# A change to a kernel

A Trainium2 kernel in Tile for eight cores. Each change is traced through the code before it is run; then its result is given, and at the end why.

## The inputs

From the reference program:

~~~python
kernel_name = 'mk_decoder_preln_d1_seqx_r2_ff607e'
~~~

The reference program's inputs, by name, type and shape, before any split over the cores:

~~~text
x: bfloat16 [16, 256, 512]
ctx_1024: bfloat16 [16, 256, 512]
L0_attn_W_in: bfloat16 [2048, 512]
L0_attn_conv_w: bfloat16 [1024, 4]
L0_attn_conv_b: bfloat16 [1024]
L0_attn_W_xproj: bfloat16 [33, 1024]
L0_attn_A_log: bfloat16 [16]
L0_attn_D_param: bfloat16 [1024]
L0_attn_W_out: bfloat16 [512, 1024]
L0_xattn_Wq: bfloat16 [512, 512]
L0_xattn_bq: bfloat16 [512]
L0_xattn_Wk: bfloat16 [512, 512]
L0_xattn_bk: bfloat16 [512]
L0_xattn_Wv: bfloat16 [512, 512]
L0_xattn_bv: bfloat16 [512]
L0_xattn_Wo: bfloat16 [512, 512]
L0_xattn_bo: bfloat16 [512]
L0_ffn_Wr: bfloat16 [512, 8]
L0_ffn_br: bfloat16 [8]
L0_ffn_W1: bfloat16 [8, 512, 2048]
L0_ffn_b1: bfloat16 [8, 2048]
L0_ffn_W2: bfloat16 [8, 2048, 512]
L0_ffn_b2: bfloat16 [8, 512]
~~~

## The kernel

This version passes the check below. Parts that the changes do not touch are left out, as marked.

~~~python
import concourse.bass as bass
import concourse.tile as tile
from concourse import mybir
from concourse.libnrt import PhysicalAddress, get_dma_mask_from_physical, logical_to_physical_core_id
from concourse.masks import make_identity
ALL = ("core_a", "core_b", "hbm")
F32 = mybir.dt.float32
BF = mybir.dt.bfloat16
I32 = mybir.dt.int32
U32 = mybir.dt.uint32
OP = mybir.AluOpType
AF = mybir.ActivationFunctionType
X = mybir.AxisListType.X
# ... lines 14 to 25 left out
def kernel(tc, ins, outs):
    nc = tc.nc
    V, S, G, T = nc.vector, nc.scalar, nc.gpsimd, nc.tensor
    out = outs[0]
    cnt = [0]
    def evac(o, i):
        cnt[0] += 1
        if cnt[0] % 2:
# ... lines 34 to 39 stand in the diff
        sh[axis] = n
        return a.broadcast_to(sh)
    main = tc.sbuf_pool(name="main", bufs=1)
    dram = tc.tile_pool(name="dram", bufs=1, space=bass.MemoryType.DRAM)
    with main as mp, dram as dp:
        midp = tc.sbuf_pool(name="mid", bufs=1)
        mid = midp.__enter__()
        ident = mp.tile([128, 128], BF, name="ident")
        make_identity(nc, ident[:])
        ones = mp.tile([1, 512], BF, name="ones")
        G.memset(ones[:], 1.0)
        ones128 = mp.tile([128, 128], BF, name="ones128")
        G.memset(ones128[:], 1.0)
        zer = mid.tile([128, 2048], BF, name="zer")
# ... lines 54 to 60 stand in the diff
        G.memset(bmask[:], 1.0)
        G.affine_select(out=bmask[:], in_=bmask[:], pattern=[[-16, 8], [0, 32]], compare_op=OP.is_ge, fill=0.0,
                        base=0, channel_multiplier=1)
        G.affine_select(out=bmask[:], in_=bmask[:], pattern=[[16, 8], [0, 32]], compare_op=OP.is_ge, fill=0.0,
                        base=15, channel_multiplier=-1)
        sel = mid.tile([128, 8, 32], F32, name="sel")
        G.memset(sel[:], 0.0)
        G.tensor_copy(out=sel[:, :, 15:16], in_=bmask[:, :, 0:1])
        cmask = mid.tile([128, 2, 256], F32, name="cmask")
        G.memset(cmask[:], 1.0)
        G.affine_select(out=cmask[:], in_=cmask[:], pattern=[[-128, 2], [1, 256]], compare_op=OP.is_ge, fill=0.0,
                        base=0, channel_multiplier=-1)
        iota8 = mp.tile([128, 8], F32, name="iota8")
        G.iota(iota8[:], pattern=[[1, 8]], base=0, channel_multiplier=0, allow_small_or_imprecise_dtypes=True)
        iotab = mp.tile([128, 128], BF, name="iotab")
        G.iota(iotab[:], pattern=[[1, 128]], base=1, channel_multiplier=0, allow_small_or_imprecise_dtypes=True)
        iota16 = mid.tile([128, 16], F32, name="iota16")
        G.iota(iota16[:], pattern=[[1, 16]], base=1, channel_multiplier=0, allow_small_or_imprecise_dtypes=True)
        steps = mp.tile([128, 4, 16], F32, name="steps")
        for it in range(4):
            G.tensor_scalar(out=steps[:, it, :], in0=iota16[:], scalar1=16.0 ** -(it + 1), scalar2=None, op0=OP.mult)
        thr6 = mp.tile([128, 6], F32, name="thr6")
        G.iota(thr6[:], pattern=[[128, 6]], base=1, channel_multiplier=0, allow_small_or_imprecise_dtypes=True)
        G.memset(thr6[:, 5:6], float(CAP + 1))
        vals = mp.tile([128, 32, 4], F32, name="vals")
# ... lines 86 to 95 stand in the diff
        bqk = mid.tile([128, 2, 4], BF, name="bqk")
        bvo = mid.tile([1, 2, 512], BF, name="bvo")
        Wr = mp.tile([128, 4, 8], BF, name="Wr")
        br = mp.tile([1, 8], BF, name="br")
        WA = mid.tile([128, 8, 1536], BF, name="WA")
# ... lines 101 to 104 left out
        def wt_all(w, k):
            h, o = (k // 4, 1024 + (k % 4) * 128) if w == "out" else (k // 2, OFF[w] + (k % 2) * 128)
            return WA[:].rearrange("p (m h) f -> p m h f", h=2)[:, :, h, o:o + 128]
        def m4(ps):
            return ps.rearrange("p (m q) -> p m q", m=4)
        x1 = mid.tile([128, 4, 512], F32, name="x1")
# ... lines 111 to 115 left out
        bad = mp.tile([128, 4], F32, name="bad")
        recs = mid.tile([128, 8, 8], F32, name="recs")
        mhalf = mp.tile([128, 2], F32, name="mhalf")
        G.memset(mhalf[:], -0.5)
        G.memset(vaug[:, :, :, 32:33], 1.0)
# ... lines 121 to 133 stand in the diff
            for i, j in enumerate(js):
                V.tensor_scalar(out=dst[:, j, :], in0=src[:, j, :], scalar1=mv[:, i, 0:1], scalar2=rs[:, i:i + 1], op0=OP.subtract, op1=OP.mult)
        def act_T(dstT, src, ps, tiles=range(4), eng=None):
            for j in tiles:
                tp = ps.tile([128, 4, 128], BF, name="tp")
                for k in range(4):
                    T.transpose(out=tp[:, k, :], in_=src[:, j, k * 128:(k + 1) * 128], identity=ident[:])
                dst = dstT[:, :, j * 128:(j + 1) * 128]
                if eng is S:
                    S.copy(out=dst, in_=tp[:])
                elif eng is V:
                    V.tensor_copy(out=dst, in_=tp[:])
                else:
                    evac(dst, tp[:])
        with tc.sbuf_pool(name="pa", bufs=1) as pa, tc.psum_pool(name="psT", bufs=3) as psT, tc.psum_pool(name="psM", bufs=5) as psM:
            def load(o, i):
                nc.sync.dma_start(out=o, in_=i)
            ctr = pa.tile([128, 4, 512], BF, name="ctr")
            cw = pa.tile([128, 8, 4], BF, name="cw")
            cbb = pa.tile([128, 8], BF, name="cbb")
            Db = pa.tile([128, 8], BF, name="Db")
            alb = pa.tile([128, 1], BF, name="alb")
            Wxr = pa.tile([33, 1024], BF, name="Wxr")
            wnr = pa.tile([128, 2, 512], BF, name="wnr")
            war = pa.tile([128, 4, 256], BF, name="war")
            wor = pa.tile([128, 512], BF, name="wor")
            with nc.allow_non_contiguous_dma(reason="small"):
                load(wnr[:], ins["L0_attn_W_in"][:, :].rearrange("(u p) d -> p u d", p=128))
                load(xs[:], ins["x"][:, :, :].rearrange("b t d -> (b t) d").rearrange("(j p) d -> p j d", p=128))
                for i, w in enumerate("kvqo"):
                    load(war[:, i, :], ins["L0_xattn_W" + w][:, :])
                load(wor[:], ins["L0_attn_W_out"][:, :])
                load(ctr[:], ins["ctx_1024"][:, :, :].rearrange("b t d -> (b t) d").rearrange("(i p) d -> p i d", p=128))
                load(cw[:], ins["L0_attn_conv_w"][:, :].rearrange("(c p) k -> p c k", p=128))
                load(bqk[:, 1, :], ins["L0_xattn_bk"][:].rearrange("(c p) -> p c", p=128))
                load(cbb[:], ins["L0_attn_conv_b"][:].rearrange("(c p) -> p c", p=128))
                load(Wxr[:], ins["L0_attn_W_xproj"][:, :])
                for i in range(8):
                    load(alb[16 * i:16 * i + 16, :], ins["L0_attn_A_log"][:].rearrange("(s o) -> s o", o=1))
                load(Db[:], ins["L0_attn_D_param"][:].rearrange("(c p) -> p c", p=128))
                load(bvo[:, 0, :], ins["L0_xattn_bv"][:].rearrange("(o d) -> o d", o=1))
                load(bqk[:, 0, :], ins["L0_xattn_bq"][:].rearrange("(c p) -> p c", p=128))
                load(bvo[:, 1, :], ins["L0_xattn_bo"][:].rearrange("(o d) -> o d", o=1))
                load(Wr[:], ins["L0_ffn_Wr"][:, :].rearrange("(k p) e -> p k e", p=128))
                load(br[:], ins["L0_ffn_br"][:].rearrange("(o d) -> o d", o=1))
                load(b1[:], ins["L0_ffn_b1"][0].rearrange("(c p) -> p c", p=128))
                load(b2[:], ins["L0_ffn_b2"][:, :])
            WinT = pa.tile([128, 8, 4, 256], BF, name="WinT")
            wnm = pa.tile([128, 1024], BF, name="wnm")
            wam = pa.tile([128, 1536], BF, name="wam")
            with tc.high_priority():
                tp = psT.tile([128, 8, 128], BF, name="tp")
# ... lines 186 to 192 stand in the diff
                        T.transpose(out=tp[:, 2 * i + k, :], in_=war[:, i, k * 128:(k + 1) * 128], identity=ident[:])
                V.tensor_copy(out=wam[:, 0:1024], in_=tp[:].rearrange("p a q -> p (a q)"))
                tp = psT.tile([128, 8, 128], BF, name="tp")
                for k in range(4):
                    T.transpose(out=tp[:, k, :], in_=wor[:, k * 128:(k + 1) * 128], identity=ident[:])
                V.tensor_copy(out=wam[:, 1024:1536], in_=tp[:, 0:4, :].rearrange("p a q -> p (a q)"))
            with tc.collective(replica_groups=GROUPS, shared_outs=[WinT[:], WA[:]], sems=2) as cl:
                n1 = cl.remote_dma_broadcast_einops(WinT[:].rearrange("p r k o -> p r (k o)"), wnm[:], remote_sem=cl.sems[0], repeat="R p f -> S p R f")
                n2 = cl.remote_dma_broadcast_einops(WA[:], wam[:], remote_sem=cl.sems[1], repeat="R p f -> S p R f")
                cl.wait_inc(cl.sems[0], n1, acquire=[WinT[:]])
# ... lines 203 to 219 stand in the diff
                        continue
                    if c < 4:
                        S.mul(diag[:, c, k, :], ident[:], cwf[:, c, k:k + 1])
                    else:
                        G.tensor_scalar(out=diag[:, c, k, :], in0=ident[:], scalar1=cwf[:, c, k:k + 1], scalar2=None, op0=OP.mult)
            G.memset(zer[:], 0.0)
# ... lines 226 to 232 stand in the diff
            S.activation(out=Ac[:], in_=alb[:], func=AF.Exp)
            V.tensor_scalar(out=Ac[:], in0=Ac[:], scalar1=-1.0, scalar2=None, op0=OP.mult)
            V.tensor_scalar(out=bad[:, 2:3], in0=Ac[:], scalar1=-25.0, scalar2=None, op0=OP.is_ge)
            xp = pa.tile([128, 8, 2, 260], BF, name="xp")
            V.memset(xp[:, :, :, 0:4], 0.0)
            sz = mid.tile([128, 8, 512], BF, name="sz")
            xc = pa.tile([128, 8, 512], BF, name="xc")
            xd = mid.tile([128, 8, 512], BF, name="xd")
            xct = mid.tile([128, 4, 1024], BF, name="xct")
            mxc = mid.tile([128, 10], F32, name="mxc")
            mxj = mid.tile([128, 512], BF, name="Lm")
            cacc = [pa.tile([128, 512], F32, name=f"cacc{i}") for i in range(2)]
            def conv(c):
                if c in DVE_CONV:
                    ps2 = cacc[c // 2 % 2]
                    av = ps2[:].rearrange("p (b t) -> p b t", b=2)
                    V.tensor_scalar(out=av, in0=xp[:, c, :, 1:257], scalar1=cwf[:, c, 0:1], scalar2=None, op0=OP.mult)
                    for k in range(1, 4):
                        V.scalar_tensor_tensor(out=av, in0=xp[:, c, :, 1 + k:257 + k], scalar=cwf[:, c, k:k + 1], in1=av, op0=OP.mult, op1=OP.add)
                else:
                    ps2 = psM.tile([128, 512], F32, name="mm")
                    for k in range(4):
                        T.matmul(ps2[:].rearrange("p (b t) -> p b t", b=2), lhsT=diag[:, c, k, :], rhs=xp[:, c, :, 1 + k:257 + k],
                                 start=k == 0, stop=k == 3)
# ... lines 257 to 268 stand in the diff
                S.activation(out=sz[:, c, :], in_=ps[:], func=AF.Silu)
                conv(c)
            tpx = psT.tile([128, 8, 64], BF, name="tp")
            for c in range(8):
# ... lines 273 to 287 stand in the diff
            dt = pa.tile([128, 512], F32, name="dt")
            la = mid.tile([128, 512], F32, name="la")
            Bb = mid.tile([128, 512], F32, name="Bb")
            an = pa.tile([128, 2], F32, name="an")
            tmp = pa.tile([128, 512], F32, name="tmp")
            cum = pa.tile([128, 512], F32, name="cum")
            eL = pa.tile([128, 512], F32, name="eL")
# ... lines 295 to 301 stand in the diff
                S.activation(out=dt[:], in_=dt[:], func=AF.Exp)
# ... lines 303 to 328 stand in the diff
                    T.matmul(m4(ps[:]), lhsT=ctT[:, k, m * 128:(m + 1) * 128], rhs=wt_all("v", k), start=k == 0, stop=False)
                T.matmul(ps[:], lhsT=ones[:, 0:128], rhs=bvo[:, 0, :], start=False, stop=True)
                S.copy(out=vaug[:, m, :, 0:32], in_=ps[:].rearrange("p (h d) -> p h d", d=32))
        with tc.sbuf_pool(name="late", bufs=1, side="right") as lp:
            W1 = lp.tile([128, 4, 2048], BF, name="W1")
# ... lines 334 to 338 left out
            G.memset(xg[:], 0.0)
# ... lines 340 to 344 left out
            nc.sync.dma_start(out=W1[:], in_=ins["L0_ffn_W1"][0].rearrange("(k p) h -> p k h", p=128))
            nc.sync.dma_start(out=W2[:], in_=ins["L0_ffn_W2"][0].rearrange("(k p) h -> p k h", p=128))
            with tc.sbuf_pool(name="pb", bufs=1) as pb, tc.sbuf_pool(name="pe", bufs=4) as pe, \
                    tc.psum_pool(name="psS", bufs=2) as psS, tc.psum_pool(name="psO", bufs=1) as psO, \
                    tc.psum_pool(name="psM2", bufs=2) as psM, tc.psum_pool(name="psT2", bufs=1) as psT:
                cc = pb.tile([128, 4, 512], BF, name="cc")
                ccT = pb.tile([128, 4, 512], BF, name="ccT")
# ... lines 352 to 355 left out
                V.tensor_scalar(out=bqf[:], in0=bqk[:, 0, :], scalar1=isq, scalar2=None, op0=OP.mult)
                def scan_y(b):
                    bs = halves[b]
                    for kt in range(2):
                        ps = psM.tile([128, 512], F32, name="mm")
                        T.matmul(ps[:, 0:256], lhsT=Rm[:, b * 256 + kt * 128:b * 256 + kt * 128 + 128], rhs=Lm[:, bs], start=True, stop=True)
                        V.tensor_tensor(out=MT[:, b, kt, :], in0=ps[:, 0:256], in1=cmask[:, kt, :], op=OP.mult)
                    for c2 in range(4):
                        ps = psM.tile([128, 512], F32, name="mm")
                        for q in range(2):
                            c = 2 * c2 + q
                            T.matmul(ps[:, q * 256:q * 256 + 256], lhsT=xct[:, 2 * b, c * 128:(c + 1) * 128], rhs=MT[:, b, 0, :], start=True, stop=False)
                            T.matmul(ps[:, q * 256 + 128:q * 256 + 256], lhsT=xct[:, 2 * b + 1, c * 128:(c + 1) * 128], rhs=MT[:, b, 1, 128:256], start=False, stop=True)
# ... lines 369 to 389 stand in the diff
                    V.tensor_scalar(out=bad[:, 1:2], in0=bad[:, 1:2], scalar1=mxc[:, 9:10], scalar2=98.0, op0=OP.mult, op1=OP.is_le)
                def k_proj(m):
                    ps = psM.tile([128, 512], F32, name="mm")
                    for k in range(4):
                        T.matmul(ps[:], lhsT=wt("k", k, m), rhs=ctT[:, k, :], start=k == 0, stop=k == 3)
                    S.activation(out=kT[:, m, :], in_=ps[:], func=AF.Identity, bias=bkf[:, m:m + 1])
                def q_proj(b):
                    act_T(x1nT, x1n, psT, tiles=(2 * b, 2 * b + 1), eng=S)
                    for m2 in range(2):
                        ps = psM.tile([128, 512], F32, name="mm")
                        for q in range(2):
                            m = 2 * m2 + q
                            for k in range(4):
                                T.matmul(ps[:, q * 256:q * 256 + 256], lhsT=wt("q", k, m), rhs=x1nT[:, k, halves[b]], start=k == 0, stop=k == 3)
                            V.tensor_scalar(out=qT[:, m, halves[b]], in0=ps[:, q * 256:q * 256 + 256], scalar1=isq, scalar2=bqf[:, m:m + 1], op0=OP.mult, op1=OP.add)
                def wo(j):
                    act_T(ccT, cc, psT, tiles=(j,), eng=V)
                    ps = psM.tile([128, 512], F32, name="mm")
                    for m in range(4):
                        T.matmul(m4(ps[:]), lhsT=ccT[:, m, j * 128:(j + 1) * 128], rhs=wt_all("o", m), start=m == 0, stop=False)
                    T.matmul(ps[:], lhsT=ones[:, 0:128], rhs=bvo[:, 1, :], start=False, stop=True)
# ... lines 411 to 437 stand in the diff
                    V.tensor_copy(out=lg[:, j, :], in_=ps[:, 0:8])
                    V.max(out=mx[:, j, :], in_=lg[:, j, :])
                    V.max_index(out=mi[:, j, :], in_max=mx[:, j, :], in_values=lg[:, j, :])
                def attention(b, fill):
                    def scores(n):
                        hg, rp = n // 2, n % 2
                        sc = psS.tile([128, 2, 512], F32, name="sc")
                        for kt in range(2):
                            for ri in range(2):
                                r = rp * 2 + ri
                                T.matmul(sc[:, ri, kt * 256:kt * 256 + 256],
                                         lhsT=kT[32 * r:32 * r + 32, hg, b * 256 + kt * 128:b * 256 + kt * 128 + 128],
                                         rhs=qT[32 * r:32 * r + 32, hg, halves[b]], start=True, stop=True)
                        ex = pe.tile([128, 2, 512], BF, name="ex")
                        S.activation(out=ex[:], in_=sc[:], func=AF.Exp)
                        return ex
                    ex = scores(0)
                    po = None
                    for n in range(8):
                        nxt = scores(n + 1) if n < 7 else None
                        for f in fill.get(n, ()):
                            f()
                        hg, rp = n // 2, n % 2
                        if rp == 0:
                            po = psO.tile([128, 2, 4, 33], F32, name="po")
                        for ri in range(2):
                            for qt in range(2):
                                for kt in range(2):
                                    T.matmul(po[:, qt, rp * 2 + ri, :], lhsT=ex[:, ri, kt * 256 + qt * 128:kt * 256 + qt * 128 + 128],
                                             rhs=vaug[:, 2 * b + kt, n * 2 + ri, :], start=kt == 0, stop=kt == 1)
                        ex = nxt
                        if rp == 1:
                            rec = recs[:, 4 * b + hg, :].rearrange("p (q h) -> p q h", q=2)
                            V.reciprocal(out=rec, in_=po[:, :, :, 32])
# ... lines 472 to 479 stand in the diff
                    xch = fb.tile([128, 2, 8, 128], BF, name="xch")
                    pr = fb.tile([128, 3, 2, 16, 16], F32, name="pr")
                    for t in range(256):
                        if t % 128 == 0:
                            for b in range(2):
                                for c0 in (0, 4):
                                    tp = psT.tile([128, 4, 128], BF, name="tp")
                                    for c in range(4):
                                        T.transpose(out=tp[:, c, :], in_=xct[:, 2 * b + t // 128, (c0 + c) * 128:(c0 + c + 1) * 128], identity=ident[:])
                                    V.tensor_copy(out=xch[:, b, c0:c0 + 4, :], in_=tp[:])
                        if t % 16 == 0:
                            with nc.allow_non_contiguous_dma(reason="16 tokens of a state"):
                                for w in range(3):
                                    for b in range(2):
                                        nc.sync.dma_start(out=pr[:, w, b], in_=bc(pdr[w, :, b * 256 + t:b * 256 + t + 16], 0, 128))
                            S.activation(out=pr[:, 0], in_=pr[:, 0], func=AF.Exp)
                        a_, b_, c_ = (bc(pr[:, w, :, :, t % 16], 2, 8) for w in range(3))
                        V.tensor_tensor(out=H[:], in0=H[:], in1=a_, op=OP.mult)
                        V.tensor_tensor(out=h2[:], in0=bc(xch[:, :, :, t % 128], 3, 16), in1=b_, op=OP.mult)
                        V.tensor_tensor(out=H[:], in0=H[:], in1=h2[:], op=OP.add)
                        V.tensor_scalar(out=H[:], in0=H[:], scalar1=-100.0, scalar2=100.0, op0=OP.max, op1=OP.min)
                        V.tensor_tensor(out=h2[:], in0=H[:], in1=c_, op=OP.mult)
                        with nc.allow_low_precision(reason="y feeds a bf16 matmul"):
                            V.tensor_reduce(out=y2[:, :, :].rearrange("p c (b t) -> p b c t", b=2)[:, :, :, t], in_=h2[:], axis=X, op=OP.add)
                    for c in range(8):
                        V.tensor_tensor(out=y2[:, c, :], in0=y2[:, c, :], in1=sz[:, c, :], op=OP.mult)
                        V.tensor_tensor(out=y2[:, c, :], in0=y2[:, c, :], in1=xd[:, c, :], op=OP.add)
                def attention_exact(b, fb):
                    for n in range(16):
                        hg, r = n // 4, n % 4
                        for qt in range(2):
                            q0 = b * 256 + qt * 128
                            sc = psS.tile([128, 2, 512], F32, name="sc")
                            T.matmul(sc[:, 0, 0:256], lhsT=qT[32 * r:32 * r + 32, hg, q0:q0 + 128], rhs=kT[32 * r:32 * r + 32, hg, halves[b]], start=True, stop=True)
                            nm = fb.tile([128, 1], F32, name="nm")
                            V.tensor_reduce(out=nm[:], in_=sc[:, 0, 0:256], axis=X, op=OP.max)
                            V.tensor_scalar(out=nm[:], in0=nm[:], scalar1=-1.0, scalar2=None, op0=OP.mult)
                            P = fb.tile([128, 256], BF, name="P")
                            S.activation(out=P[:], in_=sc[:, 0, 0:256], func=AF.Exp, bias=nm[:, 0:1])
                            tp = psT.tile([128, 4, 128], BF, name="tp")
                            for kt in range(2):
                                T.transpose(out=tp[:, kt, :], in_=P[:, kt * 128:kt * 128 + 128], identity=ident[:])
                            PT = fb.tile([128, 2, 128], BF, name="PT")
                            V.tensor_copy(out=PT[:], in_=tp[:, 0:2, :])
                            po = psO.tile([128, 2, 4, 33], F32, name="po")
                            for kt in range(2):
                                T.matmul(po[:, 0, 0, :], lhsT=PT[:, kt, :], rhs=vaug[:, 2 * b + kt, n, :], start=kt == 0, stop=kt == 1)
                            V.reciprocal(out=nm[:], in_=po[:, 0, 0, 32:33])
                            V.tensor_scalar(out=cc[:, 2 * b + qt, n * 32:n * 32 + 32], in0=po[:, 0, 0, 0:32], scalar1=nm[:, 0:1], scalar2=None, op0=OP.mult)
                scan_y(0)
                out_proj(0)
                out_proj(1)
                k_proj(0)
                scan_y(1)
                k_proj(1)
                k_proj(2)
# ... lines 536 to 542 stand in the diff
                with tc.high_priority():
                    rf = recs[:].rearrange("p a c -> p (a c)")
                    V.tensor_scalar(out=rcl[:], in0=rf, scalar1=1e-30, scalar2=1e15, op0=OP.max, op1=OP.min)
                    V.tensor_tensor(out=rcl[:], in0=rcl[:], in1=rf, op=OP.is_equal)
                    V.tensor_reduce(out=bad[:, 0:1], in_=rcl[:], axis=X, op=OP.min)
                    V.tensor_tensor(out=bad[:, 1:2], in0=bad[:, 1:2], in1=bad[:, 2:3], op=OP.mult)
                    V.tensor_tensor(out=okb[:], in0=bad[:, 0:1], in1=bad[:, 1:2], op=OP.mult)
                    psf = psO.tile([128, 2, 4, 33], F32, name="po")
                    T.matmul(psf[:, 0, 0, 0:1], lhsT=ones128[:], rhs=okb[:], start=True, stop=True)
                    V.tensor_copy(out=flag[:], in_=psf[:, 0, 0, 0:1])
                wo_tail((2, 3))
                route(2)
                route(3)
                good = nc.values_load(flag[0:1, 0:1], min_val=0, max_val=128)
                with tc.If(good < 128, preferred_fallthrough_block=False):
                    with tc.sbuf_pool(name="fb", bufs=1) as fb:
# ... lines 559 to 564 left out
                        for j in range(4):
                            wo(j)
                            route(j)
            lm = lp.tile([128, 4, 8], F32, name="lm")
            V.tensor_tensor(out=lm[:], in0=mx[:], in1=mx[:, :, 0:1].broadcast_to([128, 4, 8]), op=OP.subtract)
            S.activation(out=lm[:], in_=lm[:], func=AF.Exp)
            sm = lp.tile([128, 4], F32, name="sm")
            V.tensor_reduce(out=sm[:], in_=lm[:], axis=X, op=OP.add)
            V.reciprocal(out=sm[:], in_=sm[:])
            g2 = lp.tile([128, 4, 2], F32, name="g2")
            V.tensor_tensor(out=g2[:], in0=lm[:, :, 0:2], in1=bc(sm[:], 2, 2), op=OP.mult)
# ... lines 576 to 578 left out
            for k in range(2):
                V.tensor_tensor(out=ge2[:, k], in0=bc(iota8[:], 2, 4), in1=bc(mif[:, :, k], 1, 8), op=OP.is_equal)
                V.tensor_tensor(out=ge2[:, k], in0=ge2[:, k], in1=bc(g2[:, :, k], 1, 8), op=OP.mult)
            V.tensor_tensor(out=gx[:], in0=ge2[:, 0], in1=ge2[:, 1], op=OP.add)
            midp.__exit__(None, None, None)
            with tc.sbuf_pool(name="pc", bufs=1) as pc:
                with tc.collective(replica_groups=GROUPS, shared_outs=[gm[:], xall[:]], sems=2) as cl:
                    sg, sx = cl.sems
                    n1 = cl.remote_dma_broadcast_einops(gm[:], gx[:], remote_sem=sg, rearrange="R P S F -> S P R F")
                    n2 = cl.remote_dma_broadcast_einops(xall[:, :].rearrange("(q j) d -> q (j d)", j=4), x3[:].rearrange("p j d -> p (j d)"),
                                                        remote_sem=sx, repeat="R p c -> S (R p) c")
# ... lines 590 to 592 left out
                with psC as psC:
# ... lines 594 to 596 left out
                    for it in range(4):
                        step = 16.0 ** -(it + 1)
                        cmp = pc.tile([128, 16, 32], BF, name=f"cmp{it}")
                        V.scalar_tensor_tensor(out=cmp[:], in0=bc(g, 1, 16), scalar=lo[:, 0:1], in1=bc(steps[:, it, :], 2, 32), op0=OP.subtract, op1=OP.is_ge)
                        ct = pc.tile([128, 16], BF, name=f"ct{it}")
                        with nc.allow_low_precision(reason="counts up to 32"):
                            V.tensor_reduce(out=ct[:], in_=cmp[:], axis=X, op=OP.add)
# ... lines 604 to 607 left out
                        V.tensor_scalar(out=cf_[:], in0=pk[:], scalar1=CAP - 0.5, scalar2=0.0, op0=OP.is_ge, op1=OP.add, accum_out=mt[:])
                        lo2 = pc.tile([128, 1], F32, name=f"lo{it}")
                        V.scalar_tensor_tensor(out=lo2[:], in0=mt[:], scalar=step, in1=lo[:], op0=OP.mult, op1=OP.add)
                        lo = lo2
                    hi = pc.tile([128, 1], F32, name="hi")
                    V.tensor_scalar(out=hi[:], in0=lo[:], scalar1=16.0 ** -4, scalar2=None, op0=OP.add)
# ... lines 614 to 616 left out
                    V.scalar_tensor_tensor(out=cls[:, 1, :], in0=g, scalar=lo[:, 0:1], in1=cls[:, 0, :], op0=OP.is_ge, op1=OP.subtract)
# ... lines 618 to 660 left out
                with tc.psum_pool(name="psT5", bufs=2) as psT, tc.psum_pool(name="psM5", bufs=4) as psM, tc.sbuf_pool(name="pd", bufs=1) as pd:
# ... lines 662 to 666 left out
                    for a in range(5):
                        tp = psT.tile([128, 4, 128], BF, name="tp")
# ... lines 669 to 676 left out
                            ps = psM.tile([128, 512], F32, name="mm")
# ... lines 678 to 686 left out
                    def w2_tile(h, a, earlier, after=None):
                        cs = slice(256 * h, 256 * h + 256)
                        n = min(128, CAP - a * 128)
                        ps = psM.tile([128, 256], F32, name="mm")
# ... lines 691 to 694 left out
                        if after is not None:
                            tc.add_manual_dep(ev.ins, after.ins.name, mybir.DependencyInfo(mybir.DependencyClass.NoSync, mybir.DependencyReason.SCHED_ONLY))
# ... lines 697 to 706 left out
                    def to_rank0(cl, q):
                        h, j0, j1 = parts[q]
                        cs = slice(256 * h, 256 * h + 256)
                        for arm in tc.SwitchCoreId([mybir.EngineType.Pool, mybir.EngineType.SP, mybir.EngineType.Activation], n=128):
                            rank = arm.logical % 8
                            if rank:
                                src = arm.pa.phys
                                dst = PhysicalAddress.from_phys(logical_to_physical_core_id(arm.logical - rank, 0, trn_type="TRN2"))
                                mask = get_dma_mask_from_physical(src, dst.phys)
                                cl.remote_dma(fa[q][:, rank - 1, :], fin[q][:].rearrange("p j d -> p (j d)"), remote_sem=cl.sems[2 + q], pid=dst.pnc,
                                              routing_id=dst.rid, dma_engine_mask=mask, local_sem=cl.sems[5])
# ... lines 718 to 750 left out
                        ps = psM.tile([128, 2, 256], F32, name="mm")
# ... lines 752 to 761 left out
~~~

## The check

Each version is built for the chip and then run in the instruction-level simulator with its race detector on. The run must end, and the outputs must be finite and agree with the reference within bounds. A version can fail by a data race, a semaphore race, a deadlock, NaN or inf, wrong values, a read of memory that it has not written, or a refusal by the build. The simulator fills memory that was never written with NaN and refuses most reads of bytes that still belong to an earlier tile. Tile gives a tile its slot at its first write; tiles of one tag take their slots in the order in which the code first writes them, while other ready work may be reordered; a deadlock over slots is found when the kernel is built.

## Change 1, to the kernel above

~~~diff
--- before.py
+++ after.py
@@ -34,6 +34,8 @@
             V.tensor_copy(out=o, in_=i)
         else:
             S.copy(out=o, in_=i)
+    def after(a, b):
+        tc.add_manual_dep(a.ins, b.ins.name, mybir.DependencyInfo(mybir.DependencyClass.NoSync, mybir.DependencyReason.SCHED_ONLY))
     def bc(ap, axis, n):
         a = ap.unsqueeze(axis)
         sh = list(a.shape)
@@ -54,7 +56,7 @@
         umo = mp.tile([128, 128], BF, name="umo")
         G.affine_select(out=umo[:], in_=ones128[:], pattern=[[-1, 128]], compare_op=OP.is_ge, fill=0.0,
                         base=0, channel_multiplier=1)
-        V.tensor_scalar(out=umo[:], in0=umo[:], scalar1=-1.0, scalar2=None, op0=OP.mult)
+        late_setup = [lambda: V.tensor_scalar(out=umo[:], in0=umo[:], scalar1=-1.0, scalar2=None, op0=OP.mult)]
         zc = mp.tile([128, 64], F32, name="zc")
         V.memset(zc[:], 0.0)
         bmask = mid.tile([128, 8, 32], F32, name="bmask")
@@ -86,10 +88,10 @@
         tok = mid.tile([128, 32], I32, name="tok")
         toh = mid.tile([128, 32], I32, name="toh")
         G.iota(tok[:].rearrange("p (r j) -> p r j", j=4), pattern=[[512, 8], [1, 4]], base=64, channel_multiplier=4)
-        V.tensor_scalar(out=toh[:], in0=tok[:], scalar1=6, scalar2=None, op0=OP.arith_shift_right)
-        V.tensor_scalar(out=tok[:], in0=tok[:], scalar1=63, scalar2=None, op0=OP.bitwise_and)
-        V.tensor_copy(out=vals[:, :, 0], in_=toh[:])
-        V.tensor_copy(out=vals[:, :, 1], in_=tok[:])
+        late_setup.append(lambda: V.tensor_scalar(out=toh[:], in0=tok[:], scalar1=6, scalar2=None, op0=OP.arith_shift_right))
+        late_setup.append(lambda: V.tensor_scalar(out=tok[:], in0=tok[:], scalar1=63, scalar2=None, op0=OP.bitwise_and))
+        late_setup.append(lambda: V.tensor_copy(out=vals[:, :, 0], in_=toh[:]))
+        late_setup.append(lambda: V.tensor_copy(out=vals[:, :, 1], in_=tok[:]))
         xs = mid.tile([128, 4, 512], BF, name="xs")
         b1 = mp.tile([128, 16], BF, name="b1")
         b2 = mp.tile([1, 512], BF, name="b2")
@@ -121,13 +123,15 @@
         ydr = [dp.tile([4096, 256], BF, name=f"ydr{h}") for h in range(2)]
         xall = dp.tile([4096, 512], BF, name="xall")
         pdr = dp.tile([3, 16, 512], F32, name="pdr")
-        def ln(dst, src, pool, js):
+        def ln(dst, src, pool, js, order=None):
             n = len(js)
             st = pool.tile([128, 2, 6], F32, name="st", bufs=2)
             mv = pool.tile([128, 2, 2], F32, name="mv", bufs=3)
             rs = pool.tile([128, 2], F32, name="rs", bufs=3)
             for i, j in enumerate(js):
-                V.bn_stats(out=st[:, i, :], in_=src[:, j, :])
+                first = V.bn_stats(out=st[:, i, :], in_=src[:, j, :])
+                if order is not None:
+                    after(first, order)
                 V.bn_aggr(out=mv[:, i, :], in_=st[:, i, :])
             V.tensor_scalar(out=rs[:, 0:n], in0=mv[:, 0:n, 1], scalar1=1e-5, scalar2=None, op0=OP.add)
             G.tensor_tensor(out=rs[:, 0:n], in0=rs[:, 0:n], in1=mhalf[:, 0:n], op=OP.pow)
@@ -186,7 +190,7 @@
                 for k in range(4):
                     for u in range(2):
                         T.transpose(out=tp[:, 2 * k + u, :], in_=wnr[:, u, k * 128:(k + 1) * 128], identity=ident[:])
-                V.tensor_copy(out=wnm[:], in_=tp[:].rearrange("p a q -> p (a q)"))
+                wev = V.tensor_copy(out=wnm[:], in_=tp[:].rearrange("p a q -> p (a q)"))
                 tp = psT.tile([128, 8, 128], BF, name="tp")
                 for i in range(4):
                     for k in range(2):
@@ -203,17 +207,17 @@
                 cl.wait_inc(cl.sems[1], n2, acquire=[WA[:]])
             ctT = mid.tile([128, 4, 512], BF, name="ctT")
             bkf = mid.tile([128, 4], F32, name="bkf")
-            V.tensor_copy(out=bkf[:], in_=bqk[:, 1, :])
+            late_setup.append(lambda: V.tensor_copy(out=bkf[:], in_=bqk[:, 1, :]))
             xn = pa.tile([128, 4, 512], BF, name="xn")
             xnT = pa.tile([128, 4, 512], BF, name="xnT")
             for j in (0, 2):
-                ln(xn, xs, pa, (j, j + 1))
+                ln(xn, xs, pa, (j, j + 1), wev)
                 act_T(xnT, xn, psT, tiles=(j, j + 1))
             act_T(ctT, ctr, psT)
             DVE_CONV = (1, 3, 5)
             diag = pa.tile([128, 8, 4, 128], BF, name="diag")
             cwf = pa.tile([128, 8, 4], F32, name="cwf")
-            V.tensor_copy(out=cwf[:], in_=cw[:])
+            after(V.tensor_copy(out=cwf[:], in_=cw[:]), wev)
             for c in range(8):
                 for k in range(4):
                     if c in DVE_CONV:
@@ -226,7 +230,7 @@
             for h in range(8):
                 load(ydr[h % 2][h // 2 * 1024:(h // 2 + 1) * 1024, :].rearrange("(p j) d -> p (j d)", j=8), zer[:])
             cb = pa.tile([128, 8], F32, name="cb")
-            V.tensor_copy(out=cb[:], in_=cbb[:])
+            after(V.tensor_copy(out=cb[:], in_=cbb[:]), wev)
             Dp = pa.tile([128, 8], F32, name="Dp")
             V.tensor_copy(out=Dp[:], in_=Db[:])
             Ac = pa.tile([128, 1], F32, name="Ac")
@@ -257,12 +261,17 @@
                 S.activation(out=xc[:, c, :], in_=ps2[:], func=AF.Silu, bias=cb[:, c:c + 1])
                 V.tensor_scalar(out=mxj[:], in0=xc[:, c, :], scalar1=0.3, scalar2=0.3, op0=OP.max, op1=OP.max, accum_out=mxc[:, c:c + 1])
                 G.tensor_scalar(out=xd[:, c, :], in0=xc[:, c, :], scalar1=Dp[:, c:c + 1], scalar2=None, op0=OP.mult)
+            xevs = []
             for c in range(8):
                 us = slice(c % 2 * 128, c % 2 * 128 + 128)
                 ps = psM.tile([128, 512], F32, name="mm")
                 for k in range(4):
                     T.matmul(ps[:], lhsT=WinT[:, c // 2, k, us], rhs=xnT[:, k, :], start=k == 0, stop=k == 3)
-                V.tensor_copy(out=xp[:, c, :, 4:260], in_=ps[:].rearrange("p (b t) -> p b t", b=2))
+                xev = V.tensor_copy(out=xp[:, c, :, 4:260], in_=ps[:].rearrange("p (b t) -> p b t", b=2))
+                if c == 0:
+                    for f in late_setup:
+                        after(f(), xev)
+                xevs.append(xev)
                 ps = psM.tile([128, 512], F32, name="mm")
                 for k in range(4):
                     T.matmul(ps[:], lhsT=WinT[:, 4 + c // 2, k, us], rhs=xnT[:, k, :], start=k == 0, stop=k == 3)
@@ -273,15 +282,14 @@
                 T.transpose(out=tpx[:, c, 0:33], in_=Wxr[:, c * 128:(c + 1) * 128], identity=ident[0:33, 0:33])
             Wx = pa.tile([128, 8, 3, 128], BF, name="Wx")
             for w in range(2):
-                V.tensor_copy(out=Wx[:, :, w, :].rearrange("p c (i s) -> p c i s", i=8), in_=bc(tpx[:, :, 16 * w:16 * w + 16], 2, 8))
-            V.tensor_copy(out=Wx[:, :, 2, :], in_=tpx[:, :, 32:33].broadcast_to([128, 8, 128]))
-            psd = []
-            for w in (2, 0, 1):
+                after(V.tensor_copy(out=Wx[:, :, w, :].rearrange("p c (i s) -> p c i s", i=8), in_=bc(tpx[:, :, 16 * w:16 * w + 16], 2, 8)), xevs[4 + 2 * w])
+            after(V.tensor_copy(out=Wx[:, :, 2, :], in_=tpx[:, :, 32:33].broadcast_to([128, 8, 128])), xevs[2])
+            def xproj(w):
                 ps = psM.tile([128, 512], F32, name="mm")
                 for c in range(8):
                     T.matmul(ps[:], lhsT=Wx[:, c, w, :], rhs=xc[:, c, :], start=c == 0, stop=c == 7)
-                psd.append(ps)
-            pdt, pB, pC = psd
+                return ps
+            pdt = xproj(2)
             eal = mid.tile([128, 512], F32, name="eal")
             zf = pa.tile([128, 256], F32, name="zf")
             G.memset(zf[:], 0.0)
@@ -295,7 +303,9 @@
             eR = pa.tile([128, 512], F32, name="eR")
             Rm = mid.tile([128, 512], BF, name="Rm")
             Lm = mxj
-            Cs = zer[:].bitcast(F32)[:, 0:512]
+            pCm = zer[:].bitcast(F32)[:, 0:512]
+            nan = pa.tile([128, 2], F32, name="nan")
+            E40 = 2.3538526683702e17
             halves = [slice(b * 256, b * 256 + 256) for b in range(2)]
             with tc.high_priority():
                 V.tensor_scalar(out=dt[:], in0=pdt[:], scalar1=20.0, scalar2=None, op0=OP.min)
@@ -303,26 +313,31 @@
                 S.activation(out=dt[:], in_=dt[:], func=AF.Ln, bias=1.0)
                 V.tensor_scalar(out=dt[:], in0=dt[:], scalar1=0.001, scalar2=0.1, op0=OP.max, op1=OP.min)
                 V.tensor_scalar(out=la[:], in0=dt[:], scalar1=Ac[:, 0:1], scalar2=-20.0, op0=OP.mult, op1=OP.max)
+                prev = None
                 for b, bs in enumerate(halves):
-                    V.tensor_tensor_scan(out=cum[:, bs], data0=la[:, bs], data1=zf[:], initial=0.0, op0=OP.add, op1=OP.add)
-                    V.tensor_tensor(out=tmp[:, bs], in0=cum[:, bs], in1=sel[:].rearrange("p i u -> p (i u)"), op=OP.mult)
-                    V.tensor_reduce(out=an[:, b:b + 1], in_=tmp[:, bs], axis=X, op=OP.add)
-                    V.tensor_scalar(out=eL[:, bs], in0=cum[:, bs], scalar1=an[:, b:b + 1], scalar2=40.0, op0=OP.subtract, op1=OP.min)
-                    V.tensor_scalar(out=eR[:, bs], in0=cum[:, bs], scalar1=an[:, b:b + 1], scalar2=-40.0, op0=OP.subtract, op1=OP.max)
-                    S.activation(out=eL[:, bs], in_=eL[:, bs], func=AF.Exp)
-                    S.activation(out=eR[:, bs], in_=eR[:, bs], func=AF.Exp, scale=-1.0)
-                    G.tensor_tensor(out=eL[:, bs], in0=eL[:, bs], in1=bmask[:].rearrange("p i u -> p (i u)"), op=OP.mult)
-                    V.tensor_tensor(out=Bb[:, bs], in0=pB[:, bs], in1=dt[:, bs], op=OP.mult)
-                    V.tensor_scalar(out=Bb[:, bs], in0=Bb[:, bs], scalar1=-10.0, scalar2=10.0, op0=OP.max, op1=OP.min)
-                    V.tensor_tensor(out=Rm[:, bs], in0=Bb[:, bs], in1=eR[:, bs], op=OP.mult)
-                    V.tensor_tensor(out=Lm[:, bs], in0=pC[:, bs], in1=eL[:, bs], op=OP.mult)
-            S.activation(out=eal[:], in_=la[:], func=AF.Exp)
-            S.copy(out=Cs, in_=pC[:])
+                    first = V.tensor_tensor_scan(out=cum[:, bs], data0=la[:, bs], data1=zf[:], initial=0.0, op0=OP.add, op1=OP.add)
+                    if prev is not None:
+                        after(first, prev)
+                    V.scalar_tensor_tensor(out=tmp[:, bs], in0=cum[:, bs], scalar=1.0, in1=sel[:].rearrange("p i u -> p (i u)"),
+                                           op0=OP.mult, op1=OP.mult, accum_out=an[:, b:b + 1])
+                    prev = V.tensor_scalar(out=nan[:, b:b + 1], in0=an[:, b:b + 1], scalar1=-1.0, scalar2=None, op0=OP.mult)
+                    S.activation(out=eR[:, bs], in_=cum[:, bs], func=AF.Exp, scale=-1.0, bias=an[:, b:b + 1])
+                    elast = S.activation(out=eL[:, bs], in_=cum[:, bs], func=AF.Exp, bias=nan[:, b:b + 1])
             for i in range(4):
                 tp = psT.tile([128, 8, 128], BF, name="tp")
                 for c in range(8):
                     T.transpose(out=tp[:, c, :], in_=xc[:, c, i * 128:(i + 1) * 128], identity=ident[:])
                 S.copy(out=xct[:, i, :], in_=tp[:].rearrange("p c q -> p (c q)"))
+            pB = xproj(0)
+            pC = xproj(1)
+            with tc.high_priority():
+                for b, bs in enumerate(halves):
+                    V.tensor_tensor(out=Bb[:, bs], in0=pB[:, bs], in1=dt[:, bs], op=OP.mult)
+                    V.tensor_scalar(out=Bb[:, bs], in0=Bb[:, bs], scalar1=-10.0, scalar2=10.0, op0=OP.max, op1=OP.min)
+                    V.scalar_tensor_tensor(out=Rm[:, bs], in0=eR[:, bs], scalar=E40, in1=Bb[:, bs], op0=OP.min, op1=OP.mult)
+                    V.tensor_tensor(out=pCm[:, bs], in0=pC[:, bs], in1=bmask[:].rearrange("p i u -> p (i u)"), op=OP.mult)
+                    V.scalar_tensor_tensor(out=Lm[:, bs], in0=eL[:, bs], scalar=E40, in1=pCm[:, bs], op0=OP.min, op1=OP.mult)
+            after(S.activation(out=eal[:], in_=la[:], func=AF.Exp), elast)
             for m in range(4):
                 ps = psM.tile([128, 512], F32, name="mm")
                 for k in range(4):
@@ -369,21 +384,22 @@
                         cs = slice(2 * c2, 2 * c2 + 2)
                         V.tensor_tensor(out=y2[:, cs, bs], in0=ps[:].rearrange("p (q t) -> p q t", q=2), in1=sz[:, cs, bs], op=OP.mult)
                         V.tensor_tensor(out=y2[:, cs, bs], in0=y2[:, cs, bs], in1=xd[:, cs, bs], op=OP.add)
+                x1ev = {}
                 def out_proj(j):
                     ps = psM.tile([128, 512], F32, name="mm")
                     for c in range(8):
                         T.matmul(m4(ps[:]), lhsT=y2[:, c, j * 128:(j + 1) * 128], rhs=wt_all("out", c), start=c == 0, stop=c == 7)
-                    V.tensor_tensor(out=x1[:, j, :], in0=ps[:], in1=xs[:, j, :], op=OP.add)
+                    x1ev[j] = V.tensor_tensor(out=x1[:, j, :], in0=ps[:], in1=xs[:, j, :], op=OP.add)
                     ln(x1n, x1, mid, (j,))
                 def check_scan():
                     ab = pb.tile([128, 512], F32, name="ab")
                     mdg = pb.tile([128, 128], BF, name="mdg")
-                    V.scalar_tensor_tensor(out=ab[:], in0=Bb[:], scalar=-1.0, in1=Bb[:], op0=OP.mult, op1=OP.max)
+                    after(V.scalar_tensor_tensor(out=ab[:], in0=Bb[:], scalar=-1.0, in1=Bb[:], op0=OP.mult, op1=OP.max), x1ev[2])
                     for bs in halves:
                         V.tensor_tensor_scan(out=ab[:, bs], data0=eal[:, bs], data1=ab[:, bs], initial=0.0, op0=OP.mult, op1=OP.add)
                     V.tensor_reduce(out=bad[:, 1:2], in_=ab[:], axis=X, op=OP.max)
                     V.tensor_reduce(out=mxc[:, 8:9], in_=mxc[:, 0:8], axis=X, op=OP.max)
-                    V.tensor_scalar(out=mdg[:], in0=ident[:], scalar1=mxc[:, 8:9], scalar2=None, op0=OP.mult)
+                    after(V.tensor_scalar(out=mdg[:], in0=ident[:], scalar1=mxc[:, 8:9], scalar2=None, op0=OP.mult), x1ev[2])
                     psx = psM.tile([128, 512], F32, name="mm")
                     T.matmul(psx[:, 0:128], lhsT=ones128[:], rhs=mdg[:], start=True, stop=True)
                     V.tensor_reduce(out=mxc[:, 9:10], in_=psx[:, 0:128], axis=X, op=OP.max)
@@ -411,27 +427,30 @@
                     V.tensor_tensor(out=x2[:, j, :], in0=ps[:], in1=x1[:, j, :], op=OP.add)
                     ln(x3, x2, lp, (j,))
                 wacc = {}
-                def wo_head(j):
-                    tp = psT.tile([128, 4, 128], BF, name="tp")
-                    for m in range(3):
-                        T.transpose(out=tp[:, m, :], in_=cc[:, j, m * 128:(m + 1) * 128], identity=ident[:])
-                    V.tensor_copy(out=ccT[:, 0:3, j * 128:(j + 1) * 128], in_=tp[:, 0:3, :])
-                    wacc[j] = psM.tile([128, 512], F32, name="mm")
-                    T.matmul(wacc[j][:], lhsT=ones[:, 0:128], rhs=bvo[:, 1, :], start=True, stop=False)
-                    for m in range(3):
-                        T.matmul(m4(wacc[j][:]), lhsT=ccT[:, m, j * 128:(j + 1) * 128], rhs=wt_all("o", m), start=False, stop=False)
-                def wo_tail(js):
+                def wo_part(js, ms):
                     tp = psT.tile([128, 4, 128], BF, name="tp")
                     for i, j in enumerate(js):
-                        T.transpose(out=tp[:, i, :], in_=cc[:, j, 384:512], identity=ident[:])
-                    V.tensor_copy(out=ccT[:, 3, 256:512], in_=tp[:, 0:2, :].rearrange("p a q -> p (a q)"))
+                        for q, m in enumerate(ms):
+                            T.transpose(out=tp[:, q * 2 + i, :], in_=cc[:, j, m * 128:(m + 1) * 128], identity=ident[:])
+                    n = len(ms)
+                    V.tensor_copy(out=ccT[:, ms[0]:ms[0] + n, 256:512], in_=tp[:, 0:2 * n, :].rearrange("p (m i) q -> p m (i q)", i=2))
                     for j in js:
-                        T.matmul(m4(wacc[j][:]), lhsT=ccT[:, 3, j * 128:(j + 1) * 128], rhs=wt_all("o", 3), start=False, stop=True)
+                        if ms[0] == 0:
+                            wacc[j] = psM.tile([128, 512], F32, name="mm")
+                            T.matmul(wacc[j][:], lhsT=ones[:, 0:128], rhs=bvo[:, 1, :], start=True, stop=False)
+                        for m in ms:
+                            T.matmul(m4(wacc[j][:]), lhsT=ccT[:, m, j * 128:(j + 1) * 128], rhs=wt_all("o", m), start=False, stop=m == 3)
+                def wo_tail(js):
+                    wo_part(js, (3,))
+                    for j in js:
                         V.tensor_tensor(out=x2[:, j, :], in0=wacc[j][:], in1=x1[:, j, :], op=OP.add)
                     ln(x3, x2, lp, js)
-                def route(j):
+                def route(j, mid_attention=False):
                     act_T(x3T, x3, psT, tiles=(j,), eng=V)
-                    ps = psM.tile([128, 512], F32, name="mm")
+                    if mid_attention:
+                        ps = psO.tile([128, 2, 4, 33], F32, name="po")[:, 0].rearrange("p h d -> p (h d)")
+                    else:
+                        ps = psM.tile([128, 512], F32, name="mm")
                     for k in range(4):
                         T.matmul(ps[:, 0:8], lhsT=x3T[:, k, j * 128:(j + 1) * 128], rhs=Wr[:, k, :], start=k == 0, stop=False)
                     T.matmul(ps[:, 0:8], lhsT=ones[:, 0:128], rhs=br[:], start=False, stop=True)
@@ -472,8 +491,12 @@
                             V.tensor_tensor(out=cc[:, 2 * b:2 * b + 2, hg * 128:hg * 128 + 128].rearrange("p q (h d) -> p q h d", d=32),
                                             in0=po[:, :, :, 0:32], in1=bc(rec, 3, 32), op=OP.mult)
                 def scan_exact(fb):
-                    for w, t_ in enumerate((la, Bb, Cs)):
+                    for w, t_ in enumerate((la, Bb)):
                         nc.sync.dma_start(out=pdr[w, :, :], in_=t_[0:16, :])
+                    for b in range(2):
+                        for i in range(8):
+                            ts = slice(b * 256 + 32 * i, b * 256 + 32 * i + 32)
+                            nc.sync.dma_start(out=pdr[2, :, ts], in_=pCm[16 * i:16 * i + 16, ts])
                     H = fb.tile([128, 2, 8, 16], F32, name="H")
                     V.memset(H[:], 0.0)
                     h2 = fb.tile([128, 2, 8, 16], F32, name="h2")
@@ -536,7 +559,7 @@
                 k_proj(3)
                 q_proj(0)
                 attention(0, {0: [lambda: out_proj(2)], 1: [lambda: out_proj(3)], 3: [check_scan], 5: [lambda: q_proj(1)]})
-                attention(1, {0: [lambda: wo(0)], 1: [lambda: wo(1)], 3: [lambda: route(0)], 5: [lambda: route(1)], 7: [lambda: wo_head(2), lambda: wo_head(3)]})
+                attention(1, {0: [lambda: wo(0)], 1: [lambda: wo(1)], 4: [lambda: route(0, True), lambda: wo_part((2, 3), (0, 1))], 6: [lambda: route(1, True)], 7: [lambda: wo_part((2, 3), (2,))]})
                 rcl = pb.tile([128, 64], F32, name="rcl")
                 flag = pb.tile([128, 1], I32, name="flag")
                 okb = pb.tile([128, 1], BF, name="okb")
~~~

### Trace

1. Hunks in order.
- `after(a, b)`: a NoSync edge helper.
- `umo`, `toh`, `tok`, `vals` and later `bkf`: VectorE writes become lambdas in `late_setup`.
- `ln`: optional `order` edge on each `bn_stats`.
- `wev`: names the evacuation of `wnm`. `ln`, `cwf` and `cb` are placed behind it.
- Projection loop: `xev`/`xevs` kept, `late_setup` run at c=0.
- `Wx` copies ordered behind `xevs[4]`, `xevs[6]`, `xevs[2]`. `xproj(w)` replaces the `psd` loop (tag `mm`, psM).
- `pCm` replaces `Cs` over `zer`; `nan` [128,2] and `E40` are new.
- Scan section: `accum_out=an`, unclamped exps of `cum`, min with `E40` afterwards, mask moved from `eL` to `pC`; `pB`, `pC` computed after the `xct` transposes.
- `x1ev` and the `check_scan` edges.
- `wo_part` replaces `wo_head`; `route` may take a psO tile.
- `scan_exact` gathers C from `pCm`; the fill table of `attention(1, ...)` changes.

2. Direction of `after`. The existing call `tc.add_manual_dep(ev.ins, after.ins.name, ...)` places `ev` behind `after`, and the helper passes `a.ins, b.ins.name` the same way, so a runs behind b. In every use b is created earlier: `wev` before `ln`; `xev` before `f()`; `xevs` has 8 entries before index 6 is read; `prev` is set in trip b=0 and used in trip b=1; `elast` precedes `eal`; `x1ev[2]` is set by the fill at n=0 and used by `check_scan` at n=3. Both ends are on one engine each time (VectorE, or ScalarE for `eal`), so a NoSync edge suffices. Edges that all point back in program order close no cycle by themselves. `w2_tile(h, a, earlier, after=None)` shadows the name only inside itself.

3. Late setup: does anything read these bytes before c=0? `bkf` is first read in `k_proj`, far later. In the printed code `umo` and `vals` have no reader before c=0, and their names belong to the routing part. `toh` is read from `tok` before the in-place `bitwise_and`, and the list keeps that order. `bkf` is appended before the loop, so it runs too. Lines 101-104 and 111-115 are left out. No printed early reader appears.

4. PSUM in the first phase: psT 3 + psM 5 = 8 banks, unchanged. `tpx` holds a psT slot until the `Wx` copies, which wait for `xevs[6]`. Those evacuations need psM slots, `WinT` and `xnT`, and no later psT tile. The four `xct` tiles come after `tpx`. `pdt` is read by `dt` and freed; `pB` and `pC` occupy two of five slots until the `Bb` and `pCm` lines read them. The `vaug` tiles follow with three slots free. No slot cycle.

5. New scan operands. `tmp = (cum*1.0)*sel` with `accum_out=an` replaces multiply then add-reduce. Does the accumulator add? `op1=OP.mult` here, while the passing `tensor_scalar` lines show `op1=max` and `op1=add` accumulating with op1's operation. If this form multiplied, `an` would be 0, because `sel` is nonzero at one column of 256 only. For scalar_tensor_tensor op1 combines with `in1`; the natural accumulator is a sum. The Trainium skill says an accumulator output exists but does not fix the operation for this instruction. This stays as a residual risk.

6. Clamp equivalence. Before: `eR = exp(-max(cum-an,-40))`, which equals min(exp(an-cum), e^40). Now exp(-cum+an) through `scale=-1.0, bias=an`, then `op0=OP.min` with `E40` = 2.3538526683702e17 = e^40. The same value. For `eL`, exp(cum+nan) with `nan=-an`, min E40, times `pCm`. The mask is 0/1, so masking `pC` instead of `eL` gives the same product. `zf`, `sel` and `bmask` are all written earlier.

7. Can the unclamped exp overflow? For p in block i=7, `an` = cum[239]. At column 0, cum-an is about 239 times |la|, with dt at most 0.1. For |A| near 1 that is about 24, finite. For |A| = 16 it is about 382, and exp gives inf in `eL`; `eR` likewise for block 0 at late columns. The next reader takes `min(inf, E40)` = E40, then E40*0 = 0 for `eL`, and a finite product for `Rm`. No inf*0 and no inf-inf is formed, since the min is op0. `Rm` at late columns is at most E40*10, finite in bf16 and fp32, and the product falls under `cmask`. An inf can therefore exist only in scratch. Whether `A_log` is that large is not printed, and the check as stated is on the outputs. Possible but not certain.

8. `pCm` memory. `zer` is 2048 BF = 4096 bytes; as F32 it has 1024 elements, of which 0:512 are used. The `ydr` loads read `zer` first; `pCm` is a later write to the same tile, so Tile orders it after those DMAs. `pC` is the only PSUM input of the `pCm` line. SBUF growth is `nan`, one small tile. `Lm` is still `mxj`, whose junk writes are tracked by tile.

9. `scan_exact`. Previously rows 0:16 of the unmasked C went to `pdr[2]`. Now partitions 16i..16i+15 over columns b*256+32i..+31 go there, exactly where `bmask[p,i,u]` is 1. First trip b=0,i=0: rows 0-15, columns 0-31. Last trip b=1,i=7: rows 112-127, columns 480-511. All 512 columns are covered and the values are C.

10. `wo_part` by hand. For ms=(0,1): `tp[:, q*2+i]` fills slots 0,1 (m=0, j=2,3) and 2,3 (m=1). The evacuation `(m i) q -> m (i q)` lands in `ccT[:, 0:2, 256:512]`, the columns of j=2,3. For ms=(2,) and (3,) slots 0:2 go to `ccT[:, 2:3]` and `[:, 3:4]`. Source readiness: `cc` column group hg is written at n=2*hg+1, so hg 0 and 1 exist by n=3 and the fill is at n=4; hg 2 is written at n=5 and the fill is at n=7; hg 3 precedes `wo_tail`. The group starts with the bias matmul `start=True` over the whole bank, adds m=0..3, and `stop` is at m==3.

11. psM2 has two slots. `wacc[2]` and `wacc[3]` hold both from n=4 until the adds in `wo_tail`. Is there any other `mm` tile in between? `wo(0)` and `wo(1)` run at n=0 and 1. `route(0, True)` and `route(1, True)` now use `po`. The flag uses `psO`. `route(2)` and `route(3)` follow the tail. So no wait for a third slot arises; with a plain `route` at n=6 it would.

12. psO has one slot. The fill at n=4 runs before the `if rp == 0` allocation, and the previous `po` was fully read at n=3. First writes run in code order: route's tile, then attention's. Route's tile is freed by its `lg` copy. Its needs are `x3T` through psT and no attention tile, so no cycle. The same holds at n=6. The view `[:, 0]` flattened is [128,132], and 0:8 is used. The tile is its own bank, so `start` clears no open group. This page rule is from the Trainium skill's "PSUM — Partial Sum Buffer": a first matmul clears only its own bank's bits.

13. Weighing. Slots, order and indices close. The riskiest new access is the pair of `wacc` tiles held from n=4, closed by `route(j, True)` taking `psO`. What remains is possible, not certain: the accumulator operation in step 5 and a scratch inf in step 7. The forecast is that the version passes.

Verdict before the run: it passes the check (chance of passing: 80 in 100).

### Result

The version produced NaN or inf.

~~~text
concourse.bass_interp.WorkerFailure: Worker process crashed during simulation: 2 (exit code 1), 5 (exit code 1)
Worker 2 raised bass_rust.NonfiniteError: dt.float32@cum_566_set:[[512, 128], [1, 256]]_acted has 5073 nonfinite elements, 15.4815673828125%
(The other workers' errors are in this exception's `raised`, and on stderr.)
~~~

## Why change 1 failed

Another version passed the same check. Against the failing version:

~~~diff
--- before.py
+++ after.py
@@ -304,8 +304,6 @@
             Rm = mid.tile([128, 512], BF, name="Rm")
             Lm = mxj
             pCm = zer[:].bitcast(F32)[:, 0:512]
-            nan = pa.tile([128, 2], F32, name="nan")
-            E40 = 2.3538526683702e17
             halves = [slice(b * 256, b * 256 + 256) for b in range(2)]
             with tc.high_priority():
                 V.tensor_scalar(out=dt[:], in0=pdt[:], scalar1=20.0, scalar2=None, op0=OP.min)
@@ -320,9 +318,10 @@
                         after(first, prev)
                     V.scalar_tensor_tensor(out=tmp[:, bs], in0=cum[:, bs], scalar=1.0, in1=sel[:].rearrange("p i u -> p (i u)"),
                                            op0=OP.mult, op1=OP.mult, accum_out=an[:, b:b + 1])
-                    prev = V.tensor_scalar(out=nan[:, b:b + 1], in0=an[:, b:b + 1], scalar1=-1.0, scalar2=None, op0=OP.mult)
-                    S.activation(out=eR[:, bs], in_=cum[:, bs], func=AF.Exp, scale=-1.0, bias=an[:, b:b + 1])
-                    elast = S.activation(out=eL[:, bs], in_=cum[:, bs], func=AF.Exp, bias=nan[:, b:b + 1])
+                    V.tensor_scalar(out=eR[:, bs], in0=cum[:, bs], scalar1=an[:, b:b + 1], scalar2=-40.0, op0=OP.subtract, op1=OP.max)
+                    prev = V.tensor_scalar(out=eL[:, bs], in0=cum[:, bs], scalar1=an[:, b:b + 1], scalar2=40.0, op0=OP.subtract, op1=OP.min)
+                    S.activation(out=eR[:, bs], in_=eR[:, bs], func=AF.Exp, scale=-1.0)
+                    elast = S.activation(out=eL[:, bs], in_=eL[:, bs], func=AF.Exp)
             for i in range(4):
                 tp = psT.tile([128, 8, 128], BF, name="tp")
                 for c in range(8):
@@ -334,9 +333,9 @@
                 for b, bs in enumerate(halves):
                     V.tensor_tensor(out=Bb[:, bs], in0=pB[:, bs], in1=dt[:, bs], op=OP.mult)
                     V.tensor_scalar(out=Bb[:, bs], in0=Bb[:, bs], scalar1=-10.0, scalar2=10.0, op0=OP.max, op1=OP.min)
-                    V.scalar_tensor_tensor(out=Rm[:, bs], in0=eR[:, bs], scalar=E40, in1=Bb[:, bs], op0=OP.min, op1=OP.mult)
+                    V.tensor_tensor(out=Rm[:, bs], in0=eR[:, bs], in1=Bb[:, bs], op=OP.mult)
                     V.tensor_tensor(out=pCm[:, bs], in0=pC[:, bs], in1=bmask[:].rearrange("p i u -> p (i u)"), op=OP.mult)
-                    V.scalar_tensor_tensor(out=Lm[:, bs], in0=eL[:, bs], scalar=E40, in1=pCm[:, bs], op0=OP.min, op1=OP.mult)
+                    V.tensor_tensor(out=Lm[:, bs], in0=eL[:, bs], in1=pCm[:, bs], op=OP.mult)
             after(S.activation(out=eal[:], in_=la[:], func=AF.Exp), elast)
             for m in range(4):
                 ps = psM.tile([128, 512], F32, name="mm")
~~~

The message names a [[512, 128], [1, 256]] view of `cum` after an activation, 5073 of 32768 elements nonfinite. The two new lines that read `cum` in an activation are `S.activation(out=eR[:, bs], in_=cum[:, bs], func=AF.Exp, scale=-1.0, bias=an[:, b:b + 1])` and `elast = S.activation(out=eL[:, bs], in_=cum[:, bs], func=AF.Exp, bias=nan[:, b:b + 1])`; the message does not say which.

`cum` only falls, by up to 0.1 times |`Ac`| per column and never by more than 20, since dt is at most 0.1 and `la` is clamped at -20. Each partition is anchored at its own block's column 15, so the farthest column lies up to 240 columns away. Exp passes fp32 range near 88.7, and Inf is written.

The parent clamped the difference with `scalar2=40.0 ... op1=OP.min` and `scalar2=-40.0 ... op1=OP.max` before Exp. The change clamps afterwards with `scalar=E40`. The deciding rule comes from the message: the simulator rejects a nonfinite activation result, not only an output.

The repair restores both clamps ahead of Exp and drops the later mins. It prevents the Inf, so it cures the cause.

By arithmetic, min(Inf, E40) is finite, so the products stay finite (not run).

On a chip only the checker objects, as the printed code clamps the Inf before any product.

The trace in hindsight. Step 7 found the fault and closed it wrongly: "An inf can therefore exist only in scratch", with the check taken to concern outputs alone. The check's list of failures names "NaN or inf" without limiting it to outputs, and the message shows that a scratch Inf already decides the case. "Whether `A_log` is that large is not printed" is true. But `scalar1=-25.0, scalar2=None, op0=OP.is_ge` on `Ac`, the -20 floor on `la` and the ±40 clamps show that a wide range was expected.

Step 6 proved the values equal after the min, which says nothing of the value before it. Step 7's counting is right: for p in block 7 the anchor is column 239, since sel sits at u=15 of 32 (7*32+15).

Step 5's doubt about `accum_out` is settled for the simulator: the passing version keeps that line, so a wrong sum would have shown there.

To carry over. When a clamp is moved from before an Exp to after it, bound the Exp's argument at the farthest column, and count an Inf in scratch as a failure if the check covers values on the way.
